# A change to a kernel

A Trainium2 kernel in raw Bass. Each change is traced through the code before it is run; then its result is given, and at the end why.

## The inputs

The reference program's inputs, by name, type and shape:

~~~text
x: float32 [8, 256, 256]
ctx_512: float32 [8, 64, 64]
L0_attn_weight: float32 [2, 256]
L0_attn_bias: float32 [256]
L0_attn_decay_value: float32 [2, 1]
L0_xattn_Wq: float32 [256, 256]
L0_xattn_Wkv_expand: float32 [512, 64]
L0_xattn_Wout: float32 [256, 256]
L0_ffn_router_w: float32 [256, 8]
L0_ffn_gate_w: float32 [8, 256, 256]
L0_ffn_up_w: float32 [8, 256, 256]
L0_ffn_down_w: float32 [8, 256, 256]
L0_ffn_shared_gate_w: float32 [256, 256]
L0_ffn_shared_up_w: float32 [256, 256]
L0_ffn_shared_down_w: float32 [256, 256]
L1_attn_W_q: float32 [256, 256]
L1_attn_W_kv: float32 [256, 256]
L1_attn_W_o: float32 [256, 256]
L1_xattn_Wq: float32 [2048, 256]
L1_xattn_w_kc_q: float32 [16, 128, 192]
L1_xattn_w_kc_kv: float32 [16, 128, 64]
L1_xattn_W_qr: float32 [16, 192, 64]
L1_xattn_W_kr: float32 [16, 64, 64]
L1_xattn_Wo: float32 [256, 2048]
L1_ffn_w_gate_up: float32 [2048, 256]
L1_ffn_w_proj: float32 [256, 1024]
~~~

## The kernel

This version passes the check below. Parts that the changes do not touch are left out, as marked.

~~~python
import concourse.bass as bass
from concourse import mybir
from contextlib import ExitStack
import numpy as np
F32, F16, BF16, I32 = mybir.dt.float32, mybir.dt.float16, mybir.dt.bfloat16, mybir.dt.int32
ALU = mybir.AluOpType
ACT = mybir.ActivationFunctionType
AX = mybir.AxisListType
P = 128
NB, S, D = 8, 256, 256
T = S // P
C = D // P
L, DC = 64, 64
NH = 16
HD = D // NH
NP = NH // 2
NE = 8
KQ, DCQ, R = 128, 192, 64
FH = 1024
GRP = 64
NTOK = NB * S
LAG0, LAG1, PACE, LOADING = 1, 2, 2, 8
REGION = P + NTOK
UNITS = 4
TURNS = NB // UNITS
PARTS = 4
ETILES = 12
NT = -(-(NTOK // P + NE - 1) // ETILES) * ETILES
VW = 2 * HD + 2
EPS = 1e-5
EPS32 = float(np.finfo(np.float32).eps)
NEG = -1e30
def constants():
    c = {}
    def bf(a):
        return (np.ascontiguousarray(a, np.float32).view(np.uint32) >> 16).astype(np.uint16)
# ... lines 37 to 51 left out
    m = np.where(key[None, :] > p[:, None], NEG, 0.0)
    c["causal_rows"] = bf(np.broadcast_to(m[:, None, :], (P, 8, L)).reshape(P, 8 * L))
    c["causal_cols"] = bf(np.where((p % L)[:, None] > key[None, :], NEG, 0.0))
    h = np.arange(NH)[:, None, None, None]
    sel = -(h == 2 * np.arange(NP)[None, :, None, None] + np.arange(2)[None, None, :, None]).astype(np.float32)
    c["minus_head"] = bf(np.broadcast_to(sel, (NH, NP, 2, L)).reshape(NH, NP, P))
    c["earlier"] = (p[:, None] < p[None, :]).astype(np.float16)
    c["up_to"] = (p[:, None] <= p[None, :]).astype(np.float16)
    c["all_ones"] = np.ones((P, P), np.float16)
    e = np.arange(NE)
    c["expert_m8"] = np.broadcast_to((e - NE).astype(np.float32), (P, T, NE)).copy()
    c["region_base"] = np.broadcast_to((e * REGION + P).astype(np.float32), (P, T, NE)).copy()
    c["tile_no"] = np.broadcast_to(np.arange(NT, dtype=np.float32)[:, None], (P, NT, NE)).copy()
    c["expert_no"] = np.broadcast_to(e.astype(np.float32), (P, NT, NE)).copy()
    c["region_edges"] = np.broadcast_to((np.arange(NE + 1) * REGION).astype(np.float32), (P, NTOK // P, NE + 1)).copy()
    inv = (np.float32(1) / np.float32(10000) ** (np.arange(0, DC, 2, dtype=np.float32) / np.float32(DC))).astype(np.float32)
    ang = np.arange(L, dtype=np.float32)[:, None] * inv[None, :]
    sin, cos = np.repeat(np.sin(ang), 2, -1), np.repeat(np.cos(ang), 2, -1)
    sin[:, :DC // 2] *= -1
    c["rope_cos"] = np.tile(cos, (2, 1)).astype(np.float32)
    c["rope_sin"] = np.tile(sin, (2, 1)).astype(np.float32)
# ... lines 73 to 86 left out
class Engine:
    def __init__(self, queue, sem):
        self.q, self.sem, self.count, self.seen = queue, sem, 0, {}
    def done(self, inst):
        inst.then_inc(self.sem, 1)
        self.count += 1
        return (self.sem, self.count)
    def wait(self, *tokens):
        for token in tokens:
            if token is None:
                continue
            if isinstance(token, list):
                self.wait(*token)
                continue
            sem, value = token
            if self.seen.get(id(sem), 0) < value:
                self.q.wait_ge(sem, value)
                self.seen[id(sem)] = value
class Dma:
    def __init__(self, sem):
        self.sem, self.count = sem, 0
    def start(self, queue, out, in_):
        queue.dma_start(out, in_).then_inc(self.sem, 16)
        self.count += 16
        return (self.sem, self.count)
class Bank:
    def __init__(self, tensor):
        self.t, self.after, self.taken = tensor, None, False
    @property
    def free(self):
        return self.after
    @free.setter
    def free(self, tokens):
        self.after, self.taken = tokens, False
class Ring:
    def __init__(self, pe, banks):
        self.pe, self.banks, self.at = pe, banks, 0
    def room(self, n):
        while sum(not b.taken for b in self.banks) < n:
            yield
    def take(self):
        for _ in self.banks:
            b = self.banks[self.at % len(self.banks)]
            self.at += 1
            if not b.taken:
                self.pe.wait(b.after)
                b.after, b.taken = None, True
                return b
        raise AssertionError("no free bank")
def build(nc, A, K, out):
    ctx = ExitStack()
    with ctx:
        sems = []
        def sem(name):
            s = ctx.enter_context(nc.semaphore(name))
            sems.append(s)
            return s
        def sb(name, shape, dt=F32, scope=None):
            return (scope or ctx).enter_context(nc.sbuf_tensor(name, shape, dt))
        s_scatter = ctx.enter_context(nc.semaphore("s_scatter"))
        s_gather = [ctx.enter_context(nc.semaphore(f"s_gather{u}")) for u in range(UNITS)]
# ... lines 148 to 151 left out
        def dma_group(name):
            d = Dma(sem(name))
            dmas.append(d)
            return d
        d_const = dma_group("d_const")
# ... lines 157 to 161 left out
        banks = [Bank(ctx.enter_context(nc.psum_tensor(f"bank{i}", [P, 512], F32))) for i in range(8)]
        ring = Ring(pe, banks)
        def meet():
            for d in dmas:
                if d.count:
                    sp.wait((d.sem, d.count))
            nc.all_engine_barrier()
            nc.sync.sem_clear(range(min(s.num for s in sems), max(s.num for s in sems) + 1))
            nc.all_engine_barrier()
            for e in engines:
                e.count, e.seen = 0, {}
            for d in dmas:
                d.count = 0
            for b in banks:
                b.after, b.taken = None, False
        kc = {}
        first = ("identity", "all_ones")
        late = ("dft", "dft_back", "decay_steps", "decay_mask", "tile_no", "expert_no", "region_edges", "rope_cos", "rope_sin")
        def place_table(name, scope=None):
            ap, dt, shape = K[name]
            kc[name] = sb("c_" + name, list(shape), dt, scope)
        def load_table(name, group):
            return group.start(nc.sync, kc[name][:], K[name][0])
# ... lines 185 to 187 left out
        def pair(name, shape, dt=F16, scope=None):
            return sb(name + "_hi", shape, dt, scope), sb(name + "_lo", shape, dt, scope)
# ... lines 190 to 195 left out
        bias_row = sb("bias_row", [P, D])
        slot_of = sb("slot_of", [P, NTOK // P])
        made_at = sb("made_at", [P, NTOK // P + UNITS * T], I32)
        minus_half = sb("minus_half", [P, T])
        seen = [sb(f"seen{u}", [P, NE], F16) for u in range(UNITS)]
        tile_rows = sb("tile_rows", [1, NT], I32)
        tile_exp = sb("tile_exp", [1, NT], I32)
        early = ctx.enter_context(ExitStack())
        w_mix = pair("w_mix", [P, C, S], scope=early)
# ... lines 205 to 212 left out
        sent = nc.dram_tensor("sent_rows", (NE * REGION, D), F32).ap()
        x_mid = nc.dram_tensor("x_mid", (NB + UNITS, S, D), F32).ap()
        made = nc.dram_tensor("made_rows", (NT * P, D), F32).ap()
        def split(ps, pair_, after, also=None):
            hi, lo = pair_
            act.wait(after, also)
            th = act.done(nc.scalar.activation(hi, ps, ACT.Copy))
            dve.wait(after, also, th)
            tl = dve.done(nc.vector.tensor_tensor(lo, ps, hi, ALU.subtract))
            return [th, tl]
        def mm3(o, lhs, rhs, start, stop):
            nc.tensor.matmul(o, lhs[0], rhs[0], start=start, stop=False)
            nc.tensor.matmul(o, lhs[0], rhs[1], start=False, stop=False)
            return nc.tensor.matmul(o, lhs[1], rhs[0], start=False, stop=stop)
        def cut(pair_, *idx):
            return tuple(x[idx] for x in pair_)
        def transposes(blocks, after, dt=F32):
            b = ring.take()
            pe.wait(after)
            view = b.t[:, :] if dt == F32 else b.t[:, :].bitcast(dt)
            for (c0, m, src) in blocks:
                n = src.shape[0]
                last = nc.tensor.transpose(view[0:m, c0:c0 + n], src, kc["identity" if dt == F32 else "identity_bf"][0:n, 0:n])
            return b, view, pe.done(last)
        with ExitStack() as pre:
# ... lines 238 to 254 left out
            def rows(a):
                return a.rearrange("(c p) n -> p c n", p=P)
            t_mix = None
            for o, i in ((steps[:], K["decay_steps"][0]), (dmask[:], K["decay_mask"][0]),
                         (wrow[:], A["L0_attn_weight"][1:2, :].broadcast_to([P, S])),
                         (bias_row[:], A["L0_attn_bias"].rearrange("(a n) -> a n", a=1).broadcast_to([P, S])),
                         *((kc[name][:], K[name][0]) for name in first),
                         (dv[:], A["L0_attn_decay_value"].rearrange("a b -> b a").broadcast_to([P, 2]))):
                t_mix = d_mix.start(nc.sync, o, i)
            for c in range(C):
                t_mix = d_mix.start(nc.sync, wcol[:, c:c + 1],
                                      A["L0_attn_weight"][0:1, c * P:(c + 1) * P].rearrange("a p -> p a"))
            for name in K:
                if name not in late + first:
                    t_const = load_table(name, d_const)
            loads = (((raw_t["q0"][:], rows(A["L0_xattn_Wq"])), (raw_t["o0"][:], rows(A["L0_xattn_Wout"])),
# ... lines 271 to 276 left out
            for group, of_group in zip(d_unit, loads):
                for o, i in of_group:
                    t = group.start(nc.sync, o, i)
                t_group.append(t)
            t_cross, t_spectral, t_shared = t_group
            pool.done(nc.gpsimd.memset(minus_half[:], -0.5))
            pool.done(nc.gpsimd.memset(seen[0][:], 0.0))
            dve.wait(t_mix)
            t = dve.done(nc.vector.tensor_scalar(dv[:], dv[:], 0.9, 1.0, ALU.max, ALU.min))
            pool.wait(t, t_mix)
            for n in range(2):
                base = dv[:, n:n + 1].unsqueeze(2).broadcast_to([P, 2, C])
                t = pool.done(nc.gpsimd.tensor_tensor(power[n][:], base, steps[:], ALU.pow))
            dve.wait(t)
# ... lines 291 to 312 left out
            def turned(raw, loaded):
                return transposes([(c * D + o * P, P, raw[:, o, c * P:(c + 1) * P])
                                         for c in range(C) for o in range(C)], loaded)
# ... lines 316 to 344 left out
            def __init__(self, u, scope, tag):
                self.u, self.load = u, d_unit[u]
                self.x = sb(f"{tag}_x{u}", [P, T, D], F32, scope)
                self.y = sb(f"{tag}_y{u}", [P, T, D], F32, scope)
                self.xT = pair_in(f"{tag}_xT{u}", [P, C, S], scope)
                self.stats = sb(f"{tag}_stats{u}", [P, T, 6], F32, scope)
                self.mv = sb(f"{tag}_mv{u}", [P, T, 2], F32, scope)
                self.rstd = sb(f"{tag}_rstd{u}", [P, T], F32, scope)
                self.x_ready = self.xT_ready = self.xT_read = None
        def pair_in(name, shape, scope, dt=F16):
            return sb(name + "_hi", shape, dt, scope), sb(name + "_lo", shape, dt, scope)
        def layernorm(U, y_ready):
# ... lines 357 to 368 left out
            for t in range(T):
                tok = dve.done(nc.vector.tensor_scalar(U.x[:, t, :], U.y[:, t, :], U.mv[:, t, 0:1], U.rstd[:, t:t + 1],
                                                       ALU.subtract, ALU.mult))
            U.x_ready = tok
            yield
        def turn_x(U):
            yield from ring.room(1)
            b, v, t = transposes([(c * S + s * P, P, U.x[:, s, c * P:(c + 1) * P])
                                          for c in range(C) for s in range(T)], U.x_ready)
            yield
            U.xT_ready = b.free = split(v[:, :].rearrange("p (c n) -> p c n", c=C), cut(U.xT, slice(None)), t, U.xT_read)
        def project(U, lhs, w, chunks, o, ready):
            pe.wait(ready)
            for t in range(T):
                for c in range(chunks):
                    last = mm3(o[:, t * D:(t + 1) * D], cut(lhs, slice(None), c, slice(t * P, (t + 1) * P)),
                               cut(w, slice(None), c, slice(None)), c == 0, c == chunks - 1)
            return pe.done(last)
        def add_to(U, dest, ps, a, after, scale=1.0):
            dve.wait(after)
            return dve.done(nc.vector.scalar_tensor_tensor(dest, ps[:, :].rearrange("p (t n) -> p t n", t=T), scale, a,
                                                           ALU.mult, ALU.add))
        def load0(U, B, i):
            u = U.u
            tl = U.load.start(nc.sync, U.x[:], A["x"][bass.ds(i * UNITS + u, 1), :, :].rearrange("a (t p) n -> p (a t) n", p=P))
            for half in range(2):
                tl = U.load.start(nc.sync, B.ctx[half * L:(half + 1) * L, :],
                                  A["ctx_512"][bass.ds(i * UNITS + u, 1), :, :].rearrange("a l n -> (a l) n"))
            U.x_ready = tl
        def layer0(U, B, i):
# ... lines 399 to 405 left out
            pool.wait(tl)
            xb = pool.done(nc.gpsimd.tensor_tensor(U.y[:], U.x[:], bias_row[:].unsqueeze(1).broadcast_to([P, T, D]), ALU.add))
            yield from ring.room(1)
            b = ring.take()
# ... lines 410 to 423 left out
            for part in range(2):
                k_ready = pool.done(nc.gpsimd.tensor_tensor(
                    B.kBD[part][:, :, :, :],
                    B.kT[part][:, :].rearrange("p (m k) -> p m k", m=C).unsqueeze(2).broadcast_to([P, C, 8, L]),
                    kc["head_rows"][:].unsqueeze(1).unsqueeze(3).broadcast_to([P, C, 8, L]), ALU.mult))
            vp = b.t[:, D:2 * D].rearrange("p (n j e) -> p n j e", n=NP, j=2)
            act.wait(t, kv_read)
# ... lines 431 to 433 left out
            for j in range(2):
                v_ready = dve.done(nc.vector.scalar_tensor_tensor(B.vBD[1][:, :, j * HD:(j + 1) * HD], vp[:, :, j, :], kc["half_rows"][:, j:j + 1],
                                                                  B.vBD[0][:, :, j * HD:(j + 1) * HD], ALU.mult, ALU.subtract))
            b.free = [kv_read, vh, v_ready]
            yield
# ... lines 439 to 453 left out
            for t in range(T):
                for m in range(C):
# ... lines 456 to 465 left out
                    mx = b.free = dve.done(nc.vector.tensor_reduce(B.mx[:, t, m * 8:(m + 1) * 8],
                                                                   b.t[:, :].rearrange("p (h k) -> p h k", k=L), AX.X, ALU.max))
            yield
            yield from ring.room(1)
# ... lines 470 to 475 left out
            for g in range(NP // 2 + 1):
# ... lines 477 to 505 left out
                if g < NP // 2:
                    r = g % 2
                    act.wait(scored, p_done.get(g - 2), pf_read)
                    th = act.done(nc.scalar.activation(B.ph[r][:, :], b.t[:, :], ACT.Exp, scale=0.25))
                    tf = b.free = act.done(nc.scalar.activation(B.pf[r][:, :], b.t[:, :], ACT.Exp, scale=0.25))
                if g > 0 and g % 2 == 0:
# ... lines 512 to 515 left out
                    tok = bo.free = dve.done(nc.vector.tensor_tensor(
                        B.of[:, k, :].rearrange("p (g j e) -> p g j e", g=8, j=2),
                        both[:, :, 0:2 * HD].rearrange("p g (j e) -> p g j e", j=2),
                        B.rden[:].unsqueeze(3).broadcast_to([P, 8, 2, HD]), ALU.mult))
                if g < NP // 2:
                    pool.wait(tf, th, p_done.get(g - 2))
                    pf_read = pool.done(nc.gpsimd.tensor_tensor(B.pl[r][:, :], B.pf[r][:, :], B.ph[r][:, :], ALU.subtract))
                    prev = [th, pf_read]
                yield
# ... lines 525 to 547 left out
            def small(make, *after):
                dve.wait(*after)
                return dve.done(make())
            wide = [P, T, NE]
            tok = b.free = small(lambda: nc.vector.tensor_copy(B.lg[:], b.t[:, 0:T * NE].rearrange("p (t e) -> p t e", t=T)), tok)
            tok = small(lambda: nc.vector.tensor_reduce(B.top[:], B.lg[:], AX.X, ALU.max), tok)
            act.wait(tok)
            gate = act.done(nc.scalar.activation(B.score[:], B.top[:], ACT.Tanh, scale=0.5))
            tok = small(lambda: nc.vector.tensor_tensor(B.lg[:], B.lg[:], B.top[:].unsqueeze(2).broadcast_to(wide), ALU.is_equal), tok)
            tok = small(lambda: nc.vector.tensor_tensor(B.lg[:], B.lg[:], kc["expert_m8"][:], ALU.mult), tok)
            tok = small(lambda: nc.vector.tensor_reduce(B.first[:], B.lg[:], AX.X, ALU.min), tok)
            hot = small(lambda: nc.vector.tensor_tensor(B.hot[:], kc["expert_m8"][:], B.first[:].unsqueeze(2).broadcast_to(wide), ALU.is_equal), tok)
            gate = small(lambda: nc.vector.tensor_scalar(B.score[:], B.score[:], 0.5, 0.5, ALU.mult, ALU.add), gate)
            gate = small(lambda: nc.vector.tensor_tensor(B.xs, U.x[:], B.score[:].unsqueeze(2).broadcast_to([P, T, D]), ALU.mult), gate)
            yield
            yield from ring.room(1)
            b = ring.take()
            pe.wait(hot, B.seen_ready[0])
            for t in range(T):
                o = b.t[:, t * NE:(t + 1) * NE]
                nc.tensor.matmul(o, kc["earlier"][:], B.hot[:, t, :], start=True, stop=False)
                for s in range(t):
                    nc.tensor.matmul(o, kc["all_ones"][:], B.hot[:, s, :], start=False, stop=False)
                last = nc.tensor.matmul(o, kc["all_ones"][:], seen[u][:], start=False, stop=True)
            tok = pe.done(last)
            nxt = seen[(u + 1) % UNITS]
            t2 = small(lambda: nc.vector.tensor_tensor(B.cnt[:], B.hot[:, 0, :], B.hot[:, 1, :], ALU.add), hot)
            B.seen_ready[0] = small(lambda: nc.vector.tensor_tensor(nxt[:], B.cnt[:], seen[u][:], ALU.add), t2, B.seen_ready[1], tok)
            B.seen_ready[1] = tok
            tok = b.free = small(lambda: nc.vector.tensor_tensor(B.lg[:], b.t[:, 0:T * NE].rearrange("p (t e) -> p t e", t=T), kc["region_base"][:], ALU.add), tok)
            tok = small(lambda: nc.vector.tensor_tensor(B.lg[:], B.lg[:], B.hot[:], ALU.mult), tok)
            tok = small(lambda: nc.vector.tensor_reduce(B.first[:], B.lg[:], AX.X, ALU.add), tok)
            tok = small(lambda: nc.vector.tensor_copy(B.slot[:], B.first[:]), tok)
            small(lambda: nc.vector.tensor_copy(slot_of[:, bass.ds((i * UNITS + u) * T, T)], B.first[:]))
            pool.wait(tok, gate)
            for t in range(T):
# ... lines 584 to 587 left out
            for m in range(C):
# ... lines 589 to 597 left out
                h = swiglu(bb, bb.t[:, 0:S], bb.t[:, S:2 * S], B.sg[:, 0:S], B.hf[:, m * S:(m + 1) * S], tok, hidden[-1] if hidden else None)
                hidden.append(h)
                yield
            h_ready = split(B.hf.rearrange("p (m n) -> p m n", m=C), cut(B.oT, slice(None)), hidden)
# ... lines 602 to 608 left out
            d_out.start(nc.sync, x_mid[bass.ds(i * UNITS + u, 1), :, :].rearrange("a (t p) n -> p (a t) n", p=P), U.y[:])
        def swiglu(bank, gate, up, tmp, dest, after, tmp_free):
            act.wait(after, tmp_free)
            t = act.done(nc.scalar.activation(tmp, gate, ACT.Tanh, scale=0.5))
            dve.wait(t)
            t = dve.done(nc.vector.scalar_tensor_tensor(tmp, tmp, 1.0, gate, ALU.add, ALU.mult))
            dve.wait(t)
            t = dve.done(nc.vector.tensor_tensor(dest, tmp, up, ALU.mult))
            bank.free = t
            return t
        def pause(rounds):
            for _ in range(rounds):
                yield
        def prepare(W, i):
# ... lines 623 to 707 left out
            def groups(ap):
                return ap.rearrange("p (g n) -> p g n", n=GRP)
            act.wait(t_l)
            t = act.done(nc.scalar.activation(W.w16, W.raw, ACT.Copy))
            dve.wait(t)
            t = dve.done(nc.vector.tensor_reduce(W.sc32[:], groups(W.w16), AX.X, ALU.add, apply_absolute_value=True))
            dve.wait(t)
            t = dve.done(nc.vector.tensor_scalar(W.sc16[:], W.sc32[:], 1.0 / GRP, None, ALU.mult))
            dve.wait(t)
            t = dve.done(nc.vector.tensor_scalar(W.sc16[:], W.sc16[:], 1e-8, None, ALU.max))
            dve.wait(t)
            t = dve.done(nc.vector.tensor_scalar(W.sc32[:], W.sc16[:], 257.0 / 512.0, None, ALU.mult))
            yield
            sc_b = W.sc16[:].unsqueeze(2).broadcast_to([P, ng, GRP])
            th_b = W.sc32[:].unsqueeze(2).broadcast_to([P, ng, GRP])
            dve.wait(t)
            dve.done(nc.vector.scalar_tensor_tensor(groups(W.qa), groups(W.w16), 1.0, th_b, ALU.mult, ALU.is_gt))
            t = dve.done(nc.vector.scalar_tensor_tensor(groups(W.qb), groups(W.w16), -1.0, th_b, ALU.mult, ALU.is_gt))
            yield
            for o, a, b_, op in ((W.qa, W.qa, W.qb, ALU.subtract), (groups(W.qa), groups(W.qa), sc_b, ALU.mult),
                                (W.qb, W.qa, W.w16, ALU.subtract), (W.qa, W.w16, W.qb, ALU.add)):
                dve.wait(t)
                t = dve.done(nc.vector.tensor_tensor(o, a, b_, op))
# ... lines 731 to 743 left out
        def prepare_all(W, i):
            for k in range(PARTS // TURNS):
                yield from prepare(W, i * (PARTS // TURNS) + k)
        class Box:
            pass
        def interleave(gens, lag=0, beside=None, pace=1):
            rounds, left = 0, set(range(len(gens)))
            def advance(g):
                try:
                    next(g)
                    return True
                except StopIteration:
                    return False
# ... lines 757 to 764 left out
        with ExitStack() as scope:
            units, boxes = [], []
            for u in range(UNITS):
                U = Unit(u, scope, "first")
                B = Box()
                B.kBD = pair_in(f"kBD{u}", [P, C, 8, L], scope)
                B.vBD = (sb(f"vBD{u}_hi", [P, NP, VW], F16, scope), sb(f"vBD{u}_lo", [P, NP, 2 * HD], F16, scope))
                pool.done(nc.gpsimd.tensor_copy(B.vBD[0][:, :, 2 * HD:VW], kc["half_rows"][:].unsqueeze(1).broadcast_to([P, NP, 2])))
                B.qT = pair_in(f"qT{u}", [P, C, S], scope)
                B.oT = B.qT
# ... lines 775 to 779 left out
                B.pf = [pf, pf]
                B.ctx = pf[:, 0:DC]
                B.ctxT = (B.ph[1][0:DC, 0:P], B.pl[1][0:DC, 0:P])
                B.kT = (B.ph[0][:, 0:C * L], B.pl[0][:, 0:C * L])
                B.of = U.y[:, :, :]
                B.rden = sb(f"rden{u}", [P, 8, 2], F32, scope)
                B.sg, B.hf = B.ph[0][:, :].bitcast(F32), U.y[:, :, :].rearrange("p c n -> p (c n)")
                B.lg = sb(f"lg{u}", [P, T, NE], F32, scope)
                B.hot = sb(f"hot{u}", [P, T, NE], F16, scope)
                B.cnt = sb(f"cnt{u}", [P, NE], F16, scope)
                B.top, B.first, B.score = (sb(f"{n}{u}", [P, T], F32, scope) for n in ("top", "first", "score"))
                B.slot = sb(f"slot{u}", [P, T], I32, scope)
                B.xs = pf[:, :].rearrange("p (t n) -> p t n", t=T)
                units.append(U)
                boxes.append(B)
            W = Box()
            ne, nh = NE // PARTS, NH // PARTS
            stage = sb("stage", [P, ne * C * 3 * D], F32, scope)
            W.eg = stage[:, 0:ne * C * 2 * D].rearrange("p (e c n) -> p e c n", e=ne, c=C)
            W.ed = stage[:, ne * C * 2 * D:].rearrange("p (e c n) -> p e c n", e=ne, c=C)
            W.wq = stage[:, 0:nh * D].rearrange("p (h n) -> p h n", h=nh)
            W.wo = stage[:, nh * D:nh * D + C * nh * KQ].rearrange("p (c n) -> p c n", c=C)
            at = nh * D + C * nh * KQ
            W.cq = stage[:, at:at + nh * DCQ].rearrange("p (h n) -> p h n", h=nh)
            W.raw = stage[:, 0:1536]
            W.qa = stage[:, 0:768].bitcast(BF16)
            W.w16 = stage[:, 1536:2304].bitcast(BF16)
            W.qb = stage[:, 2304:3072].bitcast(BF16)
            W.free = None
            W.kr = stage[0:DC, at + nh * DCQ:at + nh * DCQ + nh * R].rearrange("p (h n) -> p h n", h=nh)
            W.ckv = sb("stage_ckv", [P, nh, DC], F32, scope)
            W.qr = sb("stage_qr", [96, 2, nh, R], F32, scope)
            W.t1 = sb("stage_t1", [96, 2, 2, D], F32, scope)
            W.t2 = sb("stage_t2", [R, 2 * D], F32, scope)
            W.t3 = sb("stage_t3", [P, 2 * D], F32, scope)
            W.krT = sb("stage_krT", [R, nh * DC], F32, scope)
            W.sc32 = sb("stage_sc32", [P, 1536 // GRP], F32, scope)
            W.sc16 = sb("stage_sc16", [P, 1536 // GRP], BF16, scope)
            meet()
            with nc.Fori(0, TURNS) as i:
                seen_ready = [None, None]
                W.free = None
                for U, B in zip(units, boxes):
                    B.seen_ready = seen_ready
                for U, B in zip(units, boxes):
                    load0(U, B, i)
                interleave([layer0(U, B, i) for U, B in zip(units, boxes)], LAG0, prepare_all(W, i), PACE)
                nc.sync.wait_ge(s_scatter, (i + 1) * (16 * T * UNITS))
                meet()
        with ExitStack() as scope:
            cnt = sb("counts", [P, NE], F32, scope)
            cnt_i = sb("counts_i", [P, NE], I32, scope)
            nt = sb("n_tiles", [P, NE], F32, scope)
            ones8 = sb("ones8", [P, NE], F32, scope)
            zeros = sb("zeros_mid", [P, D], F32, scope)
            ends = sb("tile_ends", [P, NE], F32, scope)
            past = sb("past", [P, NT, NE], F32, scope)
            tmp = sb("tile_tmp", [P, NT, NE], F32, scope)
            ex, first, mine, cap = (sb("tile_" + n, [P, NT], F32, scope) for n in ("ex", "first", "mine", "cap"))
            for name in ("tile_no", "expert_no", "region_edges"):
                place_table(name, scope)
                t_table = load_table(name, d_const)
            sp.wait(pool.done(nc.gpsimd.memset(zeros[:], 0.0)))
            for e in range(NE):
                d_zero.start(nc.sync, sent[e * REGION:e * REGION + P, :], zeros[:])
            for u in range(UNITS):
                d_zero.start(nc.sync, x_mid[NB + u, :, :].rearrange("(t p) n -> p t n", p=P), zeros[:].unsqueeze(1).broadcast_to([P, T, D]))
            dve.wait(t_table)
            t = pe.done(nc.tensor.matmul(banks[0].t[:, 0:NE], kc["all_ones"][:], seen[0][:], start=True, stop=True))
            def step(make):
                t_ = dve.done(make())
                dve.wait(t_)
            V = nc.vector
            dve.wait(t)
            step(lambda: V.tensor_copy(cnt[:], banks[0].t[:, 0:NE]))
            step(lambda: V.memset(ones8[:], 1.0))
            step(lambda: V.tensor_scalar(cnt_i[:], cnt[:], float(P - 1), None, ALU.add))
            step(lambda: V.tensor_scalar(cnt_i[:], cnt_i[:], 7, None, ALU.logical_shift_right))
            step(lambda: V.tensor_copy(nt[:], cnt_i[:]))
            step(lambda: V.tensor_tensor_scan(ends[:], ones8[:], nt[:], 0.0, ALU.mult, ALU.add))
            def wide(ap):
                return ap.unsqueeze(1).broadcast_to([P, NT, NE])
            step(lambda: V.tensor_tensor(past[:], kc["tile_no"][:], wide(ends[:]), ALU.is_ge))
            step(lambda: V.tensor_reduce(ex[:], past[:], AX.X, ALU.add))
            step(lambda: V.tensor_scalar(ex[:], ex[:], float(NE - 1), None, ALU.min))
            step(lambda: V.tensor_tensor(tmp[:], past[:], wide(nt[:]), ALU.mult))
            step(lambda: V.tensor_reduce(first[:], tmp[:], AX.X, ALU.add))
            step(lambda: V.tensor_tensor(first[:], kc["tile_no"][:, :, 0], first[:], ALU.subtract))
            step(lambda: V.tensor_scalar(mine[:], past[:, :, NE - 1], -1.0, 1.0, ALU.mult, ALU.add))
            step(lambda: V.tensor_tensor(first[:], first[:], mine[:], ALU.mult))
            step(lambda: V.tensor_tensor(tmp[:], kc["expert_no"][:], ex[:].unsqueeze(2).broadcast_to([P, NT, NE]), ALU.is_equal))
            step(lambda: V.tensor_tensor(tmp[:], tmp[:], wide(cnt[:]), ALU.mult))
            step(lambda: V.tensor_reduce(cap[:], tmp[:], AX.X, ALU.add))
            step(lambda: V.tensor_scalar(cap[:], cap[:], float(-P), None, ALU.add))
            step(lambda: V.tensor_scalar(first[:], first[:], float(P), None, ALU.mult))
            step(lambda: V.tensor_tensor(first[:], first[:], cap[:], ALU.min))
            step(lambda: V.tensor_scalar(mine[:], ex[:], float(REGION), float(P), ALU.mult, ALU.add))
            step(lambda: V.tensor_tensor(first[:], first[:], mine[:], ALU.add))
            step(lambda: V.tensor_copy(tile_rows[:], first[0:1, :]))
            step(lambda: V.tensor_copy(tile_exp[:], ex[0:1, :]))
            NW = NTOK // P
            edge = sb("edge", [P, NW, NE + 1], F32, scope)
            hot = sb("hot_all", [P, NW, NE], F32, scope)
            pick = sb("pick", [P, NW, NE], F32, scope)
            begin, last_at, late_by = (sb("x_" + n, [P, NE], F32, scope) for n in ("begin", "last", "late"))
            r_base, r_last, r_late = (sb("r_" + n, [P, NW], F32, scope) for n in ("base", "last", "late"))
            step(lambda: V.tensor_tensor(edge[:], slot_of[:].unsqueeze(2).broadcast_to([P, NW, NE + 1]), kc["region_edges"][:], ALU.is_ge))
            step(lambda: V.tensor_tensor(hot[:], edge[:, :, 0:NE], edge[:, :, 1:NE + 1], ALU.subtract))
            step(lambda: V.tensor_scalar(last_at[:], nt[:], float(P), float(-P), ALU.mult, ALU.add))
            step(lambda: V.tensor_scalar(late_by[:], cnt[:], float(-P), None, ALU.add))
            step(lambda: V.tensor_tensor(late_by[:], last_at[:], late_by[:], ALU.subtract))
            step(lambda: V.tensor_tensor(begin[:], ends[:], nt[:], ALU.subtract))
            step(lambda: V.tensor_scalar(begin[:], begin[:], float(P), None, ALU.mult))
            step(lambda: V.tensor_tensor(begin[:], begin[:], kc["region_base"][:, 0, :], ALU.subtract))
            step(lambda: V.tensor_tensor(last_at[:], last_at[:], kc["region_base"][:, 0, :], ALU.add))
            for per_expert, per_token in ((begin, r_base), (last_at, r_last), (late_by, r_late)):
                step(lambda: V.tensor_tensor(pick[:], hot[:], per_expert[:].unsqueeze(1).broadcast_to([P, NW, NE]), ALU.mult))
                step(lambda: V.tensor_reduce(per_token[:], pick[:], AX.X, ALU.add))
            step(lambda: V.tensor_tensor(r_last[:], slot_of[:], r_last[:], ALU.is_ge))
            step(lambda: V.tensor_tensor(r_late[:], r_late[:], r_last[:], ALU.mult))
            step(lambda: V.tensor_tensor(r_base[:], r_base[:], r_late[:], ALU.add))
            step(lambda: V.memset(made_at[:], 0))
            step(lambda: V.tensor_tensor(made_at[:, 0:NW], slot_of[:], r_base[:], ALU.add))
            meet()
        def expert_tile(X, i, n):
            row = nc.sync.value_load(tile_rows[0:1, bass.ds(i * ETILES + n, 1)], min_val=0, max_val=NE * REGION - P)
            e_pe = nc.tensor.value_load(tile_exp[0:1, bass.ds(i * ETILES + n, 1)], min_val=0, max_val=NE - 1)
            tl = X.load.start(nc.sync, X.x[:], sent[bass.ds(row, P), :])
            yield from ring.room(1)
            b, v, t = transposes([(c * P, P, X.x[:, c * P:(c + 1) * P]) for c in range(C)], tl)
            yield
            xT = b.free = split(v[:, 0:D], cut(X.xT, slice(None)), t)
            yield
            yield from ring.room(1)
            b = ring.take()
            pe.wait(xT)
            gu = tuple(w[:, bass.ds(e_pe, 1), :].rearrange("p a n -> p (a n)") for w in w_egu)
            dn = tuple(w[:, bass.ds(e_pe, 1), :].rearrange("p a n -> p (a n)") for w in w_ed)
            for c in range(C):
                last = mm3(b.t[:, :], cut(X.xT, slice(None), slice(c * P, (c + 1) * P)), tuple(w[:, c * 2 * D:(c + 1) * 2 * D] for w in gu), c == 0, c == C - 1)
            t = pe.done(last)
            yield
            h = swiglu(b, b.t[:, 0:D], b.t[:, D:2 * D], X.tmp[:], X.h[:], t, None)
            yield
            yield from ring.room(1)
            b, v, t = transposes([(c * P, P, X.h[:, c * P:(c + 1) * P]) for c in range(C)], h)
            yield
            hT = b.free = split(v[:, 0:D], cut(X.hT, slice(None)), t)
            yield
            yield from ring.room(1)
            b = ring.take()
            pe.wait(hT)
            for c in range(C):
                last = mm3(b.t[:, 0:D], cut(X.hT, slice(None), slice(c * P, (c + 1) * P)), tuple(w[:, c * D:(c + 1) * D] for w in dn), c == 0, c == C - 1)
            t = pe.done(last)
            yield
            act.wait(t)
            t = b.free = act.done(nc.scalar.activation(X.x[:], b.t[:, 0:D], ACT.Copy, scale=0.5))
            sp.wait(t)
            d_out.start(nc.sync, made[bass.ds((i * ETILES + n) * P, P), :], X.x[:])
        with ExitStack() as scope:
            tiles = []
            for n in range(ETILES):
                X = Box()
                X.load = d_unit[n]
                X.x, X.tmp, X.h = (sb(f"e{m}{n}", [P, D], F32, scope) for m in ("x", "tmp", "h"))
                X.xT, X.hT = (pair_in(f"e{m}{n}", [P, D], scope) for m in ("xT", "hT"))
                tiles.append(X)
            with nc.Fori(0, NT // ETILES) as i:
                interleave([expert_tile(X, i, n) for n, X in enumerate(tiles)], 1)
                meet()
        early.close()
        def rsqrt(x, y, tmp, after):
            V = nc.vector
            def step(inst):
                t = dve.done(inst)
                dve.wait(t)
                return t
            dve.wait(after)
            step(V.tensor_scalar(tmp.bitcast(I32), x.bitcast(I32), 1, None, ALU.logical_shift_right))
            step(V.tensor_scalar(y.bitcast(I32), tmp.bitcast(I32), -1.0, float(0x5F3759DF), ALU.mult, ALU.add))
            for _ in range(3):
                step(V.tensor_tensor(tmp, y, y, ALU.mult))
                step(V.scalar_tensor_tensor(tmp, tmp, -0.5, x, ALU.mult, ALU.mult))
                t = step(V.scalar_tensor_tensor(y, tmp, 1.5, y, ALU.add, ALU.mult))
            return t
        def load1(U, B, turn, after):
            u = U.u
            dve.wait(after)
            t = dve.done(nc.vector.tensor_copy(B.slot[:], made_at[:, bass.ds((turn * UNITS + u) * T, T)]))
            pool.wait(t)
            for s in range(T):
                nc.gpsimd.indirect_dma_start(B.got[:, s, :], None, made[:, :],
                                             bass.IndirectOffsetOnAxis(ap=B.slot[:, s:s + 1], axis=0)).then_inc(s_gather[u], 16)
            sp.wait(t)
            U.load.start(nc.sync, B.mid[:], x_mid[bass.ds(turn * UNITS + u, 1), :, :].rearrange("a (t p) n -> p (a t) n", p=P))
        def layer1(U, B, i):
            u = U.u
            for half in range(2):
                tl = B.ctx_load.start(nc.sync, B.ctx[half * L:(half + 1) * L, :],
                                      A["ctx_512"][bass.ds(i * UNITS + u, 1), :, :].rearrange("a l n -> (a l) n"))
            nc.vector.wait_ge(s_gather[u], (i + 1) * (16 * T))
            y_ready = y_read = dve.done(nc.vector.tensor_tensor(U.y[:], B.mid[:], B.got[:], ALU.add))
# ... lines 983 to 996 left out
            for t in range(T):
# ... lines 998 to 1009 left out
                n2 = dve.done(nc.vector.tensor_reduce(B.n2[:, t, :].rearrange("p (a h) -> p a h", a=2),
                                                      B.sq[:, t, :].rearrange("p (a k h) -> p a h k", a=2, h=NH), AX.X, ALU.add))
            rn = rsqrt(B.n2[:], B.rs[:], B.rt[:], n2)
            dve.wait(rn, raw)
            for a, scaled in enumerate((B.qc, B.kn)):
                kn = dve.done(nc.vector.tensor_tensor(
                    scaled.rearrange("p t (k h) -> p t k h", h=NH), scaled.rearrange("p t (k h) -> p t k h", h=NH),
                    B.rs[:, :, a * NH:(a + 1) * NH].unsqueeze(2).broadcast_to([P, T, 16, NH]), ALU.mult))
            yield
            kn_ready = split(B.kn, cut(B.kns, slice(None)), kn)
# ... lines 1020 to 1048 left out
            n0 = NH
            pool.done(nc.gpsimd.tensor_tensor(v4[:, :, 0, n0:], d4[:, :, 0, n0:], d4[:, :, 1, n0:], ALU.subtract))
            pool.done(nc.gpsimd.tensor_tensor(v4[:, :, 1, n0:], x4[:, :, 0, n0:], x4[:, :, 1, n0:], ALU.add))
            tok = pool.done(nc.gpsimd.tensor_copy(v4[:, :, :, 0:n0], d4[:, :, :, 0:n0]))
# ... lines 1053 to 1082 left out
            for t in range(T):
                for g in range(NP // 4):
# ... lines 1085 to 1092 left out
                    dve.wait(tok)
                    mx = b.free = dve.done(nc.vector.tensor_reduce(B.mx[:, t, g * 8:(g + 1) * 8], b.t[:, :].rearrange("p (h k) -> p h k", k=L), AX.X, ALU.max))
            yield
            yield from ring.room(1)
# ... lines 1097 to 1103 left out
            for g in range(NP // 2 + 2):
# ... lines 1105 to 1117 left out
                if g < NP // 2:
                    r = g % 2
                    act.wait(scored, p_done.get(g - 2), pf_read)
                    th = act.done(nc.scalar.activation(B.ph[r][:, :], b.t[:, :], ACT.Exp))
                    tf = b.free = act.done(nc.scalar.activation(B.pf[r][:, :], b.t[:, :], ACT.Exp))
                if g > 1:
                    bt.free = split(v[:, :], tuple(x[:, g - 2, :] for x in B.oT), of_read)
                    outs.append(bt.free)
                if g < NP // 2:
                    pool.wait(tf, th, p_done.get(g - 2))
                    pf_read = pool.done(nc.gpsimd.tensor_tensor(B.pl[r][:, :], B.pf[r][:, :], B.ph[r][:, :], ALU.subtract))
                    parts = [th, pf_read]
                if 0 < g <= NP // 2:
# ... lines 1131 to 1148 left out
                    for n, bo in enumerate(pair_banks):
                        both = bo.t[:, 0:T * (P + 2)].rearrange("p (t w) -> p t w", t=T)
                        of_ready[g - 1] = bo.free = dve.done(nc.vector.tensor_tensor(
                            B.of[:, n, :, :].rearrange("p t (j e) -> p t j e", j=2), both[:, :, 0:P].rearrange("p t (j e) -> p t j e", j=2),
                            B.rden[:, n, :, :].unsqueeze(3).broadcast_to([P, T, 2, DC]), ALU.mult))
                if g < NP // 2:
                    prev = parts
# ... lines 1156 to 1173 left out
            NG = FH // P // 2
            for g in range(NG + 1):
# ... lines 1176 to 1189 left out
                if g > 0:
                    hs.append(split(B.hf, tuple(x[:, 2 * g - 2:2 * g, :].rearrange("p m n -> p (m n)") for x in B.hT), hidden))
                    act.wait(sqs)
                    sq = act.done(nc.scalar.activation(B.s1 if g > 1 else B.ss[:], B.hf, ACT.Square))
# ... lines 1194 to 1237 left out
        with ExitStack() as scope:
# ... lines 1239 to 1244 left out
            for u in range(UNITS):
                U = Unit(u, scope, "second")
                B = Box()
# ... lines 1248 to 1262 left out
                area = sb(f"area{u}", [P, 4608], F32, scope)
                def part(first, words, dt=F32):
                    a = area[:, first:first + words]
                    return a if dt == F32 else a.bitcast(dt)
                tn = "p (t n) -> p t n"
# ... lines 1268 to 1278 left out
                B.hf, B.s1, B.sg = part(2048, 512), part(2560, 512), part(3072, 512)
                units.append(U)
                boxes.append(B)
            for U, B in zip(units, boxes):
                load1(U, B, 0, None)
# ... lines 1284 to 1289 left out
_INS = ["x", "ctx_512", "L0_attn_weight", "L0_attn_bias", "L0_attn_decay_value", "L0_xattn_Wq", "L0_xattn_Wkv_expand",
# ... lines 1291 to 1294 left out
def kernel(**inputs):
# ... lines 1296 to 1299 left out
    for name in _INS:
        a = np.ascontiguousarray(inputs[name])
        arrays["in_" + name] = a
        A[name] = nc.dram_tensor("in_" + name, a.shape, mybir.dt.from_np(a.dtype), kind="ExternalInput").ap()
    for name, a in constants().items():
        arrays["const_" + name] = a
        dt = mybir.dt.from_np(a.dtype)
        ap = nc.dram_tensor("const_" + name, a.shape, dt, kind="ExternalInput").ap()
# ... lines 1308 to 1310 left out
    out = nc.dram_tensor("out", (NB, S, D), F32, kind="ExternalOutput").ap()
# ... lines 1312 to 1315 left out
~~~

## The check

Each version is built for the chip and then run in the instruction-level simulator with its race detector on. The run must end, and the outputs must be finite and agree with the reference within bounds. A version can fail by a data race, a semaphore race, a deadlock, NaN or inf, wrong values, a read of memory that it has not written, or a refusal by the build. The simulator fills memory that was never written with NaN and refuses most reads of bytes that still belong to an earlier tile. The race detector takes semaphore waits and drains, with what follows from them, as order. Queue order serves between TensorE's matmuls and transposes, except in the row-tile case below; on another engine it does not order a compute instruction's write after an earlier compute instruction's read, whatever the distance. It also counts as data races, when nothing orders them, two engines on one PSUM bank and 32-partition quadrant, reads included; two matmuls from different row tiles of one tiling mode into one bank and quadrant; and two Pool instructions in which different Q7 cores both read or both write the same 16 partitions, the cores being counted from each operand's start partition. A wait on an engine's compute instruction covers its earlier compute instructions. Most reads of SBUF or PSUM bytes last written under another tensor's name are refused, padding included.

## Change 1, to the kernel above

~~~diff
--- before.py
+++ after.py
@@ -857,49 +857,56 @@
             step(lambda: V.tensor_scalar(cnt_i[:], cnt_i[:], 7, None, ALU.logical_shift_right))
             step(lambda: V.tensor_copy(nt[:], cnt_i[:]))
             step(lambda: V.tensor_tensor_scan(ends[:], ones8[:], nt[:], 0.0, ALU.mult, ALU.add))
+            tiles_chain, tokens_chain = [], []
             def wide(ap):
                 return ap.unsqueeze(1).broadcast_to([P, NT, NE])
-            step(lambda: V.tensor_tensor(past[:], kc["tile_no"][:], wide(ends[:]), ALU.is_ge))
-            step(lambda: V.tensor_reduce(ex[:], past[:], AX.X, ALU.add))
-            step(lambda: V.tensor_scalar(ex[:], ex[:], float(NE - 1), None, ALU.min))
-            step(lambda: V.tensor_tensor(tmp[:], past[:], wide(nt[:]), ALU.mult))
-            step(lambda: V.tensor_reduce(first[:], tmp[:], AX.X, ALU.add))
-            step(lambda: V.tensor_tensor(first[:], kc["tile_no"][:, :, 0], first[:], ALU.subtract))
-            step(lambda: V.tensor_scalar(mine[:], past[:, :, NE - 1], -1.0, 1.0, ALU.mult, ALU.add))
-            step(lambda: V.tensor_tensor(first[:], first[:], mine[:], ALU.mult))
-            step(lambda: V.tensor_tensor(tmp[:], kc["expert_no"][:], ex[:].unsqueeze(2).broadcast_to([P, NT, NE]), ALU.is_equal))
-            step(lambda: V.tensor_tensor(tmp[:], tmp[:], wide(cnt[:]), ALU.mult))
-            step(lambda: V.tensor_reduce(cap[:], tmp[:], AX.X, ALU.add))
-            step(lambda: V.tensor_scalar(cap[:], cap[:], float(-P), None, ALU.add))
-            step(lambda: V.tensor_scalar(first[:], first[:], float(P), None, ALU.mult))
-            step(lambda: V.tensor_tensor(first[:], first[:], cap[:], ALU.min))
-            step(lambda: V.tensor_scalar(mine[:], ex[:], float(REGION), float(P), ALU.mult, ALU.add))
-            step(lambda: V.tensor_tensor(first[:], first[:], mine[:], ALU.add))
-            step(lambda: V.tensor_copy(tile_rows[:], first[0:1, :]))
-            step(lambda: V.tensor_copy(tile_exp[:], ex[0:1, :]))
+            tiles_chain.append(lambda: V.tensor_tensor(past[:], kc["tile_no"][:], wide(ends[:]), ALU.is_ge))
+            tiles_chain.append(lambda: V.tensor_reduce(ex[:], past[:], AX.X, ALU.add))
+            tiles_chain.append(lambda: V.tensor_scalar(ex[:], ex[:], float(NE - 1), None, ALU.min))
+            tiles_chain.append(lambda: V.tensor_tensor(tmp[:], past[:], wide(nt[:]), ALU.mult))
+            tiles_chain.append(lambda: V.tensor_reduce(first[:], tmp[:], AX.X, ALU.add))
+            tiles_chain.append(lambda: V.tensor_tensor(first[:], kc["tile_no"][:, :, 0], first[:], ALU.subtract))
+            tiles_chain.append(lambda: V.tensor_scalar(mine[:], past[:, :, NE - 1], -1.0, 1.0, ALU.mult, ALU.add))
+            tiles_chain.append(lambda: V.tensor_tensor(first[:], first[:], mine[:], ALU.mult))
+            tiles_chain.append(lambda: V.tensor_tensor(tmp[:], kc["expert_no"][:], ex[:].unsqueeze(2).broadcast_to([P, NT, NE]), ALU.is_equal))
+            tiles_chain.append(lambda: V.tensor_tensor(tmp[:], tmp[:], wide(cnt[:]), ALU.mult))
+            tiles_chain.append(lambda: V.tensor_reduce(cap[:], tmp[:], AX.X, ALU.add))
+            tiles_chain.append(lambda: V.tensor_scalar(cap[:], cap[:], float(-P), None, ALU.add))
+            tiles_chain.append(lambda: V.tensor_scalar(first[:], first[:], float(P), None, ALU.mult))
+            tiles_chain.append(lambda: V.tensor_tensor(first[:], first[:], cap[:], ALU.min))
+            tiles_chain.append(lambda: V.tensor_scalar(mine[:], ex[:], float(REGION), float(P), ALU.mult, ALU.add))
+            tiles_chain.append(lambda: V.tensor_tensor(first[:], first[:], mine[:], ALU.add))
+            tiles_chain.append(lambda: V.tensor_copy(tile_rows[:], first[0:1, :]))
+            tiles_chain.append(lambda: V.tensor_copy(tile_exp[:], ex[0:1, :]))
             NW = NTOK // P
             edge = sb("edge", [P, NW, NE + 1], F32, scope)
             hot = sb("hot_all", [P, NW, NE], F32, scope)
             pick = sb("pick", [P, NW, NE], F32, scope)
             begin, last_at, late_by = (sb("x_" + n, [P, NE], F32, scope) for n in ("begin", "last", "late"))
             r_base, r_last, r_late = (sb("r_" + n, [P, NW], F32, scope) for n in ("base", "last", "late"))
-            step(lambda: V.tensor_tensor(edge[:], slot_of[:].unsqueeze(2).broadcast_to([P, NW, NE + 1]), kc["region_edges"][:], ALU.is_ge))
-            step(lambda: V.tensor_tensor(hot[:], edge[:, :, 0:NE], edge[:, :, 1:NE + 1], ALU.subtract))
-            step(lambda: V.tensor_scalar(last_at[:], nt[:], float(P), float(-P), ALU.mult, ALU.add))
-            step(lambda: V.tensor_scalar(late_by[:], cnt[:], float(-P), None, ALU.add))
-            step(lambda: V.tensor_tensor(late_by[:], last_at[:], late_by[:], ALU.subtract))
-            step(lambda: V.tensor_tensor(begin[:], ends[:], nt[:], ALU.subtract))
-            step(lambda: V.tensor_scalar(begin[:], begin[:], float(P), None, ALU.mult))
-            step(lambda: V.tensor_tensor(begin[:], begin[:], kc["region_base"][:, 0, :], ALU.subtract))
-            step(lambda: V.tensor_tensor(last_at[:], last_at[:], kc["region_base"][:, 0, :], ALU.add))
+            tokens_chain.append(lambda: V.tensor_tensor(edge[:], slot_of[:].unsqueeze(2).broadcast_to([P, NW, NE + 1]), kc["region_edges"][:], ALU.is_ge))
+            tokens_chain.append(lambda: V.tensor_tensor(hot[:], edge[:, :, 0:NE], edge[:, :, 1:NE + 1], ALU.subtract))
+            tokens_chain.append(lambda: V.tensor_scalar(last_at[:], nt[:], float(P), float(-P), ALU.mult, ALU.add))
+            tokens_chain.append(lambda: V.tensor_scalar(late_by[:], cnt[:], float(-P), None, ALU.add))
+            tokens_chain.append(lambda: V.tensor_tensor(late_by[:], last_at[:], late_by[:], ALU.subtract))
+            tokens_chain.append(lambda: V.tensor_tensor(begin[:], ends[:], nt[:], ALU.subtract))
+            tokens_chain.append(lambda: V.tensor_scalar(begin[:], begin[:], float(P), None, ALU.mult))
+            tokens_chain.append(lambda: V.tensor_tensor(begin[:], begin[:], kc["region_base"][:, 0, :], ALU.subtract))
+            tokens_chain.append(lambda: V.tensor_tensor(last_at[:], last_at[:], kc["region_base"][:, 0, :], ALU.add))
             for per_expert, per_token in ((begin, r_base), (last_at, r_last), (late_by, r_late)):
-                step(lambda: V.tensor_tensor(pick[:], hot[:], per_expert[:].unsqueeze(1).broadcast_to([P, NW, NE]), ALU.mult))
-                step(lambda: V.tensor_reduce(per_token[:], pick[:], AX.X, ALU.add))
-            step(lambda: V.tensor_tensor(r_last[:], slot_of[:], r_last[:], ALU.is_ge))
-            step(lambda: V.tensor_tensor(r_late[:], r_late[:], r_last[:], ALU.mult))
-            step(lambda: V.tensor_tensor(r_base[:], r_base[:], r_late[:], ALU.add))
-            step(lambda: V.memset(made_at[:], 0))
-            step(lambda: V.tensor_tensor(made_at[:, 0:NW], slot_of[:], r_base[:], ALU.add))
+                tokens_chain.append(lambda a=per_expert: V.tensor_tensor(pick[:], hot[:], a[:].unsqueeze(1).broadcast_to([P, NW, NE]), ALU.mult))
+                tokens_chain.append(lambda a=per_token: V.tensor_reduce(a[:], pick[:], AX.X, ALU.add))
+            tokens_chain.append(lambda: V.tensor_tensor(r_last[:], slot_of[:], r_last[:], ALU.is_ge))
+            tokens_chain.append(lambda: V.tensor_tensor(r_late[:], r_late[:], r_last[:], ALU.mult))
+            tokens_chain.append(lambda: V.tensor_tensor(r_base[:], r_base[:], r_late[:], ALU.add))
+            tokens_chain.append(lambda: V.memset(made_at[:], 0))
+            tokens_chain.append(lambda: V.tensor_tensor(made_at[:, 0:NW], slot_of[:], r_base[:], ALU.add))
+            last = {}
+            for k in range(max(len(tiles_chain), len(tokens_chain))):
+                for name, chain in (("tiles", tiles_chain), ("tokens", tokens_chain)):
+                    if k < len(chain):
+                        dve.wait(last.get(name))
+                        last[name] = dve.done(chain[k]())
             meet()
         def expert_tile(X, i, n):
             row = nc.sync.value_load(tile_rows[0:1, bass.ds(i * ETILES + n, 1)], min_val=0, max_val=NE * REGION - P)
~~~

### Trace

1. The diff, hunk by hunk. There is one hunk, in the middle section between the first and the second `Fori` loops.
   - `tiles_chain, tokens_chain = [], []` adds two Python lists.
   - Eighteen `step(lambda: ...)` lines become `tiles_chain.append(lambda: ...)`. They touch `past`, `ex`, `tmp`, `first`, `mine`, `cap`, `tile_rows`, `tile_exp`.
   - Nine plus six plus five further `step` lines become `tokens_chain.append(...)`. They touch `edge`, `hot`, `pick`, `last_at`, `late_by`, `begin`, `r_base`, `r_last`, `r_late`, `made_at`. The two lambdas in the `per_expert, per_token` loop gain default arguments `a=`.
   - A new loop over `k` issues one instruction of each chain in turn, with `dve.wait(last.get(name))` before it and `last[name] = dve.done(chain[k]())` after it.
   - No new tensor, bank or semaphore appears.

2. Late binding. The lambdas run after all appends, so a name rebound in between would change an operand. Names bound in `build` and used by the tile lambdas: `past, ex, tmp, first, mine, cap, nt, cnt, ends, wide, kc, tile_rows, tile_exp, V`. The lines between the appends and the loop bind `NW, edge, hot, pick, begin, last_at, late_by, r_base, r_last, r_late, per_expert, per_token`. The sets do not meet. The early tuple `first = ("identity", "all_ones")` was already replaced by `ex, first, mine, cap = (...)` before the appends. The new loop binds `last, k, name, chain`, and no lambda reads any of those.

3. Do the three trips of the `per_expert` loop collapse onto the last pair? They would with plain closures. Here `lambda a=per_expert: ... a[:]` and `lambda a=per_token: V.tensor_reduce(a[:], ...)` fix the operand when the lambda is created. The trips give (`begin`, `r_base`), (`last_at`, `r_last`), (`late_by`, `r_late`), and `chain[k]()` passes no argument, so the defaults stand.

4. Lengths and order. The tile list holds 18 entries, indices 0 to 17. The token list holds 9 + 6 + 5 = 20, indices 0 to 19. The loop runs k = 0 to 19, and `if k < len(chain)` skips tiles at 18 and 19. Inside each chain the old order is kept.

5. Semaphore values by hand. Let c be the DVE count after the scan into `ends`; its `step` ended in `dve.wait(t_)`, so c is already seen.
   - k = 0: `last.get("tiles")` is None, and `Engine.wait` skips None; `past` gets c+1. Tokens likewise: `edge` gets c+2.
   - k = 1: tiles waits c+1, and `ex` gets c+3. Tokens waits c+2, and `hot` gets c+4.
   - k = 9: tiles waits c+17, issues the second `tmp` product as c+19; tokens waits c+18, issues the first `pick` as c+20.
   - k = 17: tiles waits c+33, issues `tile_exp` as c+35; tokens waits c+34, issues `r_base` as c+36.
   - k = 18: tokens waits c+36, the memset is c+37.
   - k = 19: tokens waits c+37, the final `made_at` add is c+38.
   Every awaited value was assigned to an instruction issued earlier on the same queue, so no wait can hang.

6. Can a wait be met by the wrong increment? At k = 1 tiles waits c+1 while `edge` (c+2) may be in flight. If `edge` could finish before `past`, its increment would satisfy the wait. The Trainium skill's page on PSUM states that the VectorE queue is strict FIFO and that an engine-attached update fires at completion; under the check a wait on an engine's compute instruction covers its earlier compute instructions. The value c+1 therefore stands for `past`.

7. Which pairs are now unordered? A wait on chain entry k−1 covers everything issued before that entry. Tiles k is unordered only with tokens k−1; tokens k is unordered only with tiles k. Any shared buffer with a write in such a pair would be a race, since DVE queue order does not serve.
   - Written by tiles: `past, ex, tmp, first, mine, cap, tile_rows, tile_exp`.
   - Written by tokens: `edge, hot, pick, last_at, late_by, begin, r_base, r_last, r_late, made_at`.
   - Read by both or by one only, with no writer in either chain: `nt`, `cnt`, `ends`, `slot_of`, the `kc` tables.
   The names are close (`first` beside `last_at`, `hot` beside `ex`), but each is its own `sb(...)` tensor, live at least until `scope` closes. The intersection of one chain's writes with the other's accesses is empty.

8. Hazards inside one chain. `pick` is written at token indices 9, 11, 13 and read at 10, 12, 14. Each entry waits on its predecessor, so the write at 11 follows the read at 10. `tmp` is written at tile 3, read at 4, rewritten at 8: 8 waits on 7, issued after 4. `mine` is read at 7, rewritten at 14, read at 15. `late_by` at 3 and 4, and `begin` at 5 to 7, run in sequence. The late read of `late_by` at 13 comes after all its writes. Same-engine read-after-write on VectorE needs a wait or an explicit drain under the check, and each such pair has a wait.

9. Inputs. `cnt`, `nt`, `ends` were completed by earlier `step` waits. `tile_no`, `expert_no`, `region_edges` are covered by `dve.wait(t_table)`, the final count of three loads on `d_const`. `slot_of` was written in the first `Fori`, which ends in `meet()`. Nothing is read before its writer.

10. The ending. `step` used to wait on its own last instruction; now c+38 has no DVE wait before `meet()`. Could `sem_clear` overtake that increment, or a later reader overtake the write of `made_at`? `meet()` runs `nc.all_engine_barrier()` before and after `nc.sync.sem_clear(...)`. The barrier is a drain plus wait across the five engines, and a drain holds until the engine is fully idle. So c+38 lands before the clear. The last tile entry, c+35, is covered anyway: the memset waits c+36.

11. Consumers. `value_load` of `tile_rows` and `tile_exp`, and the copy from `made_at` in `load1`, come after that `meet()`. `e.count, e.seen = 0, {}` resets the host counters, so no stale token remains; `last` is not used again.

12. Operands and space. Instruction shapes and dtypes are the same as before; all operands start at partition 0, so there is no quadrant mismatch. The `sb` calls keep their order and sizes.

13. Weighing. No fault survives. The riskiest new access is the final `made_at` add left without its own wait; `nc.all_engine_barrier()` ahead of `sem_clear` closes it. Next is the overlap of adjacent entries from the two chains, closed by disjoint write sets. `interleave` is partly left out but is not involved here. The forecast is a pass.

Verdict before the run: it passes the check (chance of passing: 95 in 100).

### Result

The version passed the check.

## Why change 1 passed

A near version read memory that it had not written, or went out of bounds:

~~~text
RuntimeError: Attempt to read data for sbuf tensor r_last (id: 225) accessed memory that's potentially conflicting with
  - kBD0_hi (line 145, 
~~~

From that version to this one:

~~~diff
--- before.py
+++ after.py
@@ -895,6 +895,6 @@
             tokens_chain.append(lambda: V.tensor_tensor(last_at[:], last_at[:], kc["region_base"][:, 0, :], ALU.add))
             for per_expert, per_token in ((begin, r_base), (last_at, r_last), (late_by, r_late)):
-                tokens_chain.append(lambda: V.tensor_tensor(pick[:], hot[:], per_expert[:].unsqueeze(1).broadcast_to([P, NW, NE]), ALU.mult))
-                tokens_chain.append(lambda: V.tensor_reduce(per_token[:], pick[:], AX.X, ALU.add))
+                tokens_chain.append(lambda a=per_expert: V.tensor_tensor(pick[:], hot[:], a[:].unsqueeze(1).broadcast_to([P, NW, NE]), ALU.mult))
+                tokens_chain.append(lambda a=per_token: V.tensor_reduce(a[:], pick[:], AX.X, ALU.add))
             tokens_chain.append(lambda: V.tensor_tensor(r_last[:], slot_of[:], r_last[:], ALU.is_ge))
             tokens_chain.append(lambda: V.tensor_tensor(r_late[:], r_late[:], r_last[:], ALU.mult))
~~~

The change postpones every instruction: `chain[k]()` runs only after all appends. The easiest break is the loop over `(begin, r_base), (last_at, r_last), (late_by, r_late)`. A Python closure looks a name up when it is called, so plain lambdas would all use the pair left at the loop's end. The lines `lambda a=per_expert: ...` and `lambda a=per_token: V.tensor_reduce(a[:], ...)` fix each operand at creation. That rule comes from the code's language.

The near version had the plain lambdas. All three reductions would then write `r_late`, leaving `r_base` and `r_last` unwritten. The first read of either is `V.tensor_tensor(r_last[:], slot_of[:], r_last[:], ALU.is_ge)`. The message names exactly `r_last`, whose bytes still counted as those of `kBD0_hi`, a tensor of the earlier scope. In the kernel before the change, `step` called `make()` inside the loop trip, so late lookup did no harm.

The interleaving holds separately. Each entry waits on its chain predecessor, which covers everything issued before it. Only neighbouring entries of the two chains stay unordered, and neither chain writes a tensor that the other touches. The last `made_at` write precedes the barrier in `meet()`.

On a chip. No chip run of this version is shown, and a pass in the simulator leaves that open.

The trace in hindsight. The forecast was right. Step 3 decided it: it asked whether the three trips collapse onto the last pair and closed that on the default arguments, the two lines in which the near version differs. Step 2 cleared the other rebound names. Step 1 miscounts lines: its "six" are chain entries, since the loop has two `step` lines that run three times. The recount agrees: 18 and 20 entries, tiles k at c+2k+1, tokens k at c+2k+2 up to k = 17, and the last two tokens entries at c+37 and c+38. Step 10 rests on `nc.all_engine_barrier()` draining the engines, and its definition is not printed; the pass settles that doubt for the simulator. Step 7's disjoint write sets are likewise borne out by the race detector there.

To carry over. When instructions built in a Python loop are put off into a list of lambdas, check that each loop variable is bound at creation, and that no other captured name is rebound before the calls. When two such chains are interleaved on VectorE, check that neither writes what the other reads or writes.
